# Rebalancing the decoder-layer schedule: weight residues and residual scaling on the Pool engine, value-projection banks, and the order of work at the attention-to-cross-attention hand-over

A Trainium2 kernel in raw Bass, reviewed for correctness before it was run.

## The reference

~~~python
import numpy as np
import jax
import jax.numpy as jnp
def _softmax(x, axis=-1):
    return jax.nn.softmax(x, axis=axis)
def _gelu(x):
    return jax.nn.gelu(x, approximate=True)
def _silu(x):
    return jax.nn.silu(x)
def _sigmoid(x):
    return jax.nn.sigmoid(x)
def _layernorm(x, axis=-1, eps=1e-05):
    m = jnp.mean(x, axis=axis, keepdims=True)
    v = jnp.var(x, axis=axis, keepdims=True)
    return (x - m) / jnp.sqrt(v + eps)
def _scatter_add(tgt, idx, src, axis=0):
    return tgt.at[idx].add(src)
def _segment_sum(src, seg, n):
    return jax.ops.segment_sum(src, seg, n)
kernel_name = 'mk_decoder_preln_d1_seqx_r8_86183f'
def setup_inputs(seed: int=0):
    np.random.seed(seed)
    _w = jnp.asarray
    def _rec_inputs():
        import jax
        import jax.numpy as jnp
        _rk = jax.random.key(seed)
        x = 7.22e-05 + 1 * jax.random.normal(jax.random.fold_in(_rk, 1), (8, 128, 512), jnp.float32)
        _lenS = 128 - jax.random.randint(jax.random.fold_in(_rk, 7), (8,), 0, max(1, 128 // 4) + 1, jnp.int32)
        _lenS2 = 128 - jax.random.randint(jax.random.fold_in(_rk, 8), (8,), 0, max(1, 128 // 4) + 1, jnp.int32)
        _ctx_4096P = jax.random.normal(jax.random.fold_in(_rk, 11), (8, 16, 512), jnp.float32)
        _ctx_4096c = jax.random.dirichlet(jax.random.fold_in(_rk, 511), 0.3 * jnp.ones((16,), jnp.float32), (8, 128))
        _ctx_4096t = jnp.einsum('bsk,bkd->bsd', _ctx_4096c, _ctx_4096P)
        _ctx_4096t = _ctx_4096t * jax.lax.rsqrt(jnp.mean(jnp.square(_ctx_4096t)) + 1e-12) * 0.953939
        ctx_4096 = 4.13588e-05 + 0.999923 * (_ctx_4096t + 0.3 * jax.random.normal(jax.random.fold_in(_rk, 611), (8, 128, 512), jnp.float32))
        _validS = jnp.arange(128)[None, :] < _lenS[:, None]
        _validS2 = jnp.arange(128)[None, :] < _lenS2[:, None]
        _causal = jnp.tril(jnp.ones((128, 128), dtype=bool))
        mask_BxSxS2_bk0 = jnp.logical_not(jnp.broadcast_to(_validS2[:, None, :], (8, 128, 128)))
        return (x, ctx_4096, mask_BxSxS2_bk0)
    x, ctx_4096, mask_BxSxS2_bk0 = _rec_inputs()
    def _L0_attn_setup():
        import jax, jax.numpy as jnp
        import numpy as np
        from jax import lax
        BLOCK_LEN = 128
        NEG_INF = -1000000000.0
        key = jax.random.key(seed)
        ks = jax.random.split(key, 8)
        N, L, Dm = (2, 1024, 512)
        W, H, dh = (128, 16, 64)
        s = lambda fan: 1.0 / np.sqrt(fan)
        return {'inputs': jax.random.normal(ks[0], (N, L, Dm), jnp.float32), 'conv_w': jax.random.normal(ks[1], (3, Dm, 3 * W), jnp.float32) * s(3 * Dm), 'conv_b': jnp.zeros((3 * W,), jnp.float32), 'wq': jax.random.normal(ks[2], (W, H, dh), jnp.float32) * s(W), 'bq': jnp.zeros((H, dh), jnp.float32), 'wk': jax.random.normal(ks[3], (W, H, dh), jnp.float32) * s(W), 'bk': jnp.zeros((H, dh), jnp.float32), 'wv': jax.random.normal(ks[4], (W, H, dh), jnp.float32) * s(W), 'bv': jnp.zeros((H, dh), jnp.float32), 'wo': jax.random.normal(ks[5], (H, dh, W), jnp.float32) * s(H * dh), 'bo': jnp.zeros((W,), jnp.float32), 'proj_w': jax.random.normal(ks[6], (W, Dm), jnp.float32) * s(W), 'proj_b': jnp.zeros((Dm,), jnp.float32)}
    _L0_attn_all = _L0_attn_setup()
    _L0_attn_in = {k: v for k, v in _L0_attn_all.items() if k in ('conv_w', 'conv_b', 'wq', 'bq', 'wk', 'bk', 'wv', 'bv', 'wo', 'bo', 'proj_w', 'proj_b')}
    del _L0_attn_all
    def _L0_xattn_setup():
        import jax, jax.numpy as jnp
        import numpy as np
        B, LQ, LK, D, H, DH = (2, 128, 128, 512, 32, 128)
        EPS = 1e-05
        def _rmsnorm(x, weight):
            var = jnp.mean(jnp.square(x), axis=-1, keepdims=True)
            return x * jax.lax.rsqrt(var + EPS) * weight
        key = jax.random.key(seed)
        ks = jax.random.split(key, 8)
        scale = 0.02
        return {'hidden_states': jax.random.normal(ks[0], (B, LQ, D), jnp.float32), 'key_value_states': jax.random.normal(ks[1], (B, LK, D), jnp.float32), 'attention_mask': jax.random.randint(ks[2], (B, LQ, LK), 0, 2) > 0, 'position_bias': jax.random.normal(ks[3], (H, LQ, LK), jnp.float32), 'ln_weight': jnp.ones((D,), jnp.float32), 'w_q': jax.random.normal(ks[4], (H * DH, D), jnp.float32) * scale, 'w_k': jax.random.normal(ks[5], (H * DH, D), jnp.float32) * scale, 'w_v': jax.random.normal(ks[6], (H * DH, D), jnp.float32) * scale, 'w_out': jax.random.normal(ks[7], (D, H * DH), jnp.float32) * scale}
    _L0_xattn_all = _L0_xattn_setup()
    _L0_xattn_in = {k: v for k, v in _L0_xattn_all.items() if k in ('position_bias', 'ln_weight', 'w_q', 'w_k', 'w_v', 'w_out')}
    del _L0_xattn_all
    def _L0_ffn_setup():
        import jax, jax.numpy as jnp
        import numpy as np
        ALPHA = 32
        R = 16
        SCALING = ALPHA / R
        key = jax.random.key(seed)
        k1, k2, k3, k4 = jax.random.split(key, 4)
        B_, S, D = (4, 256, 512)
        H, r, O = (8, R, 512)
        x = jax.random.normal(k1, (B_, S, D), dtype=jnp.float32)
        A = jax.random.normal(k2, (H, r, D), dtype=jnp.float32) * 0.02
        Bm = jax.random.normal(k3, (H, O, r), dtype=jnp.float32) * 0.02
        Wr = jax.random.normal(k4, (H, D), dtype=jnp.float32) * 0.02
        br = jnp.zeros((H,), dtype=jnp.float32)
        return {'x': x, 'A': A, 'B': Bm, 'Wr': Wr, 'br': br}
    _L0_ffn_all = _L0_ffn_setup()
    _L0_ffn_in = {k: v for k, v in _L0_ffn_all.items() if k in ('A', 'B', 'Wr', 'br')}
    del _L0_ffn_all
    return {'x': x, 'ctx_4096': ctx_4096, 'mask_BxSxS2_bk0': mask_BxSxS2_bk0, 'L0_attn_conv_w': _L0_attn_in['conv_w'], 'L0_attn_conv_b': _L0_attn_in['conv_b'], 'L0_attn_wq': _L0_attn_in['wq'], 'L0_attn_bq': _L0_attn_in['bq'], 'L0_attn_wk': _L0_attn_in['wk'], 'L0_attn_bk': _L0_attn_in['bk'], 'L0_attn_wv': _L0_attn_in['wv'], 'L0_attn_bv': _L0_attn_in['bv'], 'L0_attn_wo': _L0_attn_in['wo'], 'L0_attn_bo': _L0_attn_in['bo'], 'L0_attn_proj_w': _L0_attn_in['proj_w'], 'L0_attn_proj_b': _L0_attn_in['proj_b'], 'L0_xattn_position_bias': _L0_xattn_in['position_bias'], 'L0_xattn_ln_weight': _L0_xattn_in['ln_weight'], 'L0_xattn_w_q': _L0_xattn_in['w_q'], 'L0_xattn_w_k': _L0_xattn_in['w_k'], 'L0_xattn_w_v': _L0_xattn_in['w_v'], 'L0_xattn_w_out': _L0_xattn_in['w_out'], 'L0_ffn_A': _L0_ffn_in['A'], 'L0_ffn_B': _L0_ffn_in['B'], 'L0_ffn_Wr': _L0_ffn_in['Wr'], 'L0_ffn_br': _L0_ffn_in['br']}
def reference(x, ctx_4096, mask_BxSxS2_bk0, L0_attn_conv_w, L0_attn_conv_b, L0_attn_wq, L0_attn_bq, L0_attn_wk, L0_attn_bk, L0_attn_wv, L0_attn_bv, L0_attn_wo, L0_attn_bo, L0_attn_proj_w, L0_attn_proj_b, L0_xattn_position_bias, L0_xattn_ln_weight, L0_xattn_w_q, L0_xattn_w_k, L0_xattn_w_v, L0_xattn_w_out, L0_ffn_A, L0_ffn_B, L0_ffn_Wr, L0_ffn_br):
    import jax
    import jax.numpy as jnp
    def _L0_attn_ref(inputs, conv_w, conv_b, wq, bq, wk, bk, wv, bv, wo, bo, proj_w, proj_b):
        import jax, jax.numpy as jnp
        import numpy as np
        from jax import lax
        BLOCK_LEN = 128
        NEG_INF = -1000000000.0
        N, L, Dm = inputs.shape
        x = lax.conv_general_dilated(inputs, conv_w, window_strides=(1,), padding='SAME', dimension_numbers=('NWC', 'WIO', 'NWC')) + conv_b
        q, k, v = jnp.split(x, 3, axis=-1)
        W_ = q.shape[-1]
        nb = L // BLOCK_LEN
        q = q.reshape(N * nb, BLOCK_LEN, W_)
        k = k.reshape(N * nb, BLOCK_LEN, W_)
        v = v.reshape(N * nb, BLOCK_LEN, W_)
        dh = wq.shape[-1]
        qh = jnp.einsum('btd,dhe->bthe', q, wq) + bq
        kh = jnp.einsum('btd,dhe->bthe', k, wk) + bk
        vh = jnp.einsum('btd,dhe->bthe', v, wv) + bv
        scale = 1.0 / jnp.sqrt(jnp.asarray(dh, qh.dtype))
        scores = jnp.einsum('bqhe,bkhe->bhqk', qh * scale, kh)
        causal = jnp.tril(jnp.ones((BLOCK_LEN, BLOCK_LEN), bool))
        scores = jnp.where(causal, scores, NEG_INF)
        p = jax.nn.softmax(scores, axis=-1)
        o = jnp.einsum('bhqk,bkhe->bqhe', p, vh)
        o = jnp.einsum('bqhe,hed->bqd', o, wo) + bo
        o = o.reshape(N, L, W_)
        return o @ proj_w + proj_b
    def _L0_xattn_ref(hidden_states, key_value_states, attention_mask, position_bias, ln_weight, w_q, w_k, w_v, w_out):
        import jax, jax.numpy as jnp
        import numpy as np
        B, LQ, LK, D, H, DH = (2, 128, 128, 512, 32, 128)
        EPS = 1e-05
        def _rmsnorm(x, weight):
            var = jnp.mean(jnp.square(x), axis=-1, keepdims=True)
            return x * jax.lax.rsqrt(var + EPS) * weight
        x = _rmsnorm(hidden_states, ln_weight)
        b, lq, _ = x.shape
        lk = key_value_states.shape[1]
        h_q = (x @ w_q.T).reshape(b, lq, H, DH)
        h_k = (key_value_states @ w_k.T).reshape(b, lk, H, DH)
        h_v = (key_value_states @ w_v.T).reshape(b, lk, H, DH)
        score = jnp.einsum('bqhd,bkhd->bhqk', h_q, h_k)
        score = score + position_bias[None]
        m = attention_mask[:, None]
        score = jnp.where(m, score, -jnp.inf)
        score = jax.nn.softmax(score, axis=-1)
        score = jnp.where(m, score, 0.0)
        attn = jnp.einsum('bhqk,bkhd->bqhd', score, h_v).reshape(b, lq, H * DH)
        out = attn @ w_out.T
        return hidden_states + out
    def _L0_ffn_ref(x, A, B, Wr, br):
        import jax, jax.numpy as jnp
        import numpy as np
        ALPHA = 32
        R = 16
        SCALING = ALPHA / R
        H = A.shape[0]
        router_logits = jnp.einsum('bsd,hd->bsh', x, Wr) + br
        scores = H * jax.nn.softmax(router_logits, axis=-1)
        low = jnp.einsum('bsd,hrd->bshr', x, A)
        out = jnp.einsum('bshr,hor,bsh->bso', low, B, scores)
        return SCALING * out
    x = x + _L0_attn_ref(_layernorm(x, axis=-1), L0_attn_conv_w, L0_attn_conv_b, L0_attn_wq, L0_attn_bq, L0_attn_wk, L0_attn_bk, L0_attn_wv, L0_attn_bv, L0_attn_wo, L0_attn_bo, L0_attn_proj_w, L0_attn_proj_b)
    x = x + _L0_xattn_ref(_layernorm(x, axis=-1), ctx_4096, mask_BxSxS2_bk0, L0_xattn_position_bias, L0_xattn_ln_weight, L0_xattn_w_q, L0_xattn_w_k, L0_xattn_w_v, L0_xattn_w_out)
    x = x + _L0_ffn_ref(_layernorm(x, axis=-1), L0_ffn_A, L0_ffn_B, L0_ffn_Wr, L0_ffn_br)
    return x
_drawn_inputs = setup_inputs
def setup_inputs(seed=0):
    import zlib
    import numpy as np
    out = dict(_drawn_inputs(seed))
    spreads = {'L0_attn_conv_b': (0.0, 0.1),
     'L0_attn_bq': (0.0, 0.42),
     'L0_attn_bk': (0.0, 0.8),
     'L0_attn_bv': (0.0, 0.1),
     'L0_attn_bo': (0.0, 0.1),
     'L0_attn_proj_b': (0.0, 0.1),
     'L0_xattn_ln_weight': (1.0, 0.2),
     'L0_ffn_br': (0.0, 0.434)}
    factors = {}
    for name, (base, spread) in spreads.items():
        noise = np.random.default_rng([zlib.crc32(name.encode()), seed]).standard_normal(out[name].shape)
        drawn = base * np.exp(spread * noise) if base else spread * noise
        out[name] = jnp.asarray(drawn.astype(out[name].dtype))
    for name, factor in factors.items():
        out[name] = (out[name] * factor).astype(out[name].dtype)
    return out
~~~

## The kernel before

This version passed the check below.

Parts that the change does not touch are left out, as marked.

~~~python
from contextlib import ExitStack
import concourse.bass as bass
from concourse import mybir
F32 = mybir.dt.float32
F32R = mybir.dt.float32r
BF16 = mybir.dt.bfloat16
I32 = mybir.dt.int32
U8 = mybir.dt.uint8
ALU = mybir.AluOpType
ACT = mybir.ActivationFunctionType
AX_X = mybir.AxisListType.X
P = 128
B = 8
D = 512
KT = D // P
TOK = B * P
HALF = TOK // 2
HB = B // 2
PAIRS = 8
ITEMS = 2 * PAIRS
XH = 32
GROUP = 4
GROUPS = XH // GROUP
E = 8
R = 16
PROJ_I = 10
PAD = P + 2
CONV = 3
CC = 3 * P
EPS = 1e-5
NEG = -1e9
MASKED = -1e30
BIG = 3e38
RING = 4
N_CONV = CONV * KT
WO_AT, PROJ_AT, CTX_AT = 6, 8, 9
G0 = CTX_AT + 2 * KT
PER_GROUP = 4 * GROUP
SLOT = {"v": [0, 1, 2, 3], "q": [4, 6, 9, 12], "k": [5, 7, 10, 13], "o": [8, 11, 14, 15]}
FIRST_SPLITS = [(8, 11), (11, 14), (14, 16)]
ORDER = sorted((i, m, h) for m, s in SLOT.items() for h, i in enumerate(s))
def decoder_layer(nc, x, ctx_t, mask, conv_w, conv_b, wq, wk, wv, bq, bk, bv, wo, bo, proj_w, proj_b,
                  pos, lnw, xq, xk, xv, xo, aw, bw, br, out):
    with ExitStack() as ctx:
        def sb(name, shape, dt=F32):
            return ctx.enter_context(nc.sbuf_tensor(name, shape, dt))
        def sem(name):
            return ctx.enter_context(nc.semaphore(name))
# ... lines 49 to 101 left out
        lmx = sb("lmx", [P, HB])
        lsum = sb("lsum", [P, HB])
        lr = sb("lr", [P, HB])
        scw = sb("scw", [P, HB, E])
        bank = [ctx.enter_context(nc.psum_tensor(f"bank{i}", [P, 512], F32)) for i in range(8)]
        S2, T2, PVB, J0, J1, Y = bank[0:2], bank[2:4], bank[4], bank[5], bank[6], bank[7]
        OB, SX, TX = bank[0:4], bank[4], bank[7]
        CB = [bank[2], bank[3], bank[4], bank[0], bank[1], bank[7]]
        LOW, ROUTE, GT, FB = [J0, bank[2]], [J1, bank[3]], [bank[4], bank[0]], [J0, J1, bank[7], bank[4]]
        VB = [bank[2], bank[3], J0, J1]
        XB = [bank[0], bank[1], bank[0], bank[1]] + bank[0:4]
        TURN = [J0, J1] * 2 + [bank[0], bank[1]] * 2
        PJ = [J0, J1, J0, J1, bank[2], bank[3], bank[4], bank[7]]
        x_ld = [sem(f"x_ld{n}") for n in range(2)]
        cst_ld, mask_ld, lnw_ld = sem("cst_ld"), sem("mask_ld"), sem("lnw_ld")
        w_ld = [sem(f"w_ld{i}") for i in range(RING)]
        pb_ld = [sem(f"pb_ld{h}") for h in range(GROUP)]
        w_hi, w_lo = sem("w_hi"), sem("w_lo")
        tap_ld = [sem(f"tap_ld{t}") for t in range(CONV)]
        tap_hi, tap_lo = sem("tap_hi"), sem("tap_lo")
        id_rdy, cz_rdy, pads_rdy, projb_add, mask_rdy, any_rdy = (
            sem("id_rdy"), sem("cz_rdy"), sem("pads_rdy"), sem("projb_add"), sem("mask_rdy"), sem("any_rdy"))
        xn_rdy, tp_mm, xt_hi, xt_lo, h_rdy, st_rdy = (
            sem("xn_rdy"), sem("tp_mm"), sem("xt_hi"), sem("xt_lo"), sem("h_rdy"), sem("st_rdy"))
        cv_mm, cv_hi, cv_lo = sem("cv_mm"), sem("cv_hi"), sem("cv_lo")
        qh_mm, kh_mm, qh_sb, kh_sb = sem("qh_mm"), sem("kh_mm"), sem("qh_sb"), sem("kh_sb")
        va_mm, va_even, va_odd = sem("va_mm"), sem("va_even"), sem("va_odd")
# ... lines 129 to 163 left out
        xw = {"q": xq, "k": xk, "v": xv, "o": xo}
        def slot_of(pos):
            return pos % RING
        def group_item(j):
            _, m, h = ORDER[j]
            return m, h, w_r[m][:, 0, h, :], w_r[m][:, 1, h, :]
        def pos_v(first, h):
            return pos[bass.ds(first + h, 1), :, :].rearrange("a q k -> (a q) k")
        block = ctx.enter_context(nc.Block())
        @block.sync
        def _(sp):
            def load_static(pos, src, cols):
                if pos >= RING:
                    sp.wait_ge(w_lo, pos - RING + 1)
                dst = ring[:, slot_of(pos), 0:cols]
                if len(src.shape) == 3:
                    dst = dst.rearrange("p (j c) -> p j c", j=src.shape[1])
                sp.dma_start(dst, src).then_inc(w_ld[slot_of(pos)], 16)
            xv_ = x.rearrange("b t d -> t b d")
            sp.dma_start(acc[:, 0:HB, :], xv_[:, 0:HB, :]).then_inc(x_ld[0], 16)
# ... lines 184 to 193 left out
            with sp.Fori(0, GROUPS - 1) as g:
                for j in range(PER_GROUP):
                    m, h, _, _ = group_item(j)
                    if m == "q":
                        sp.wait_ge(bm_rdy, 8 * g + 4 + h + 1)
                        sp.dma_start(pb[:, h, :], pos_v((g + 1) * GROUP, h)).then_inc(pb_ld[h], 16)
                    pos = G0 + PER_GROUP + j
                    sp.wait_ge(w_lo, PER_GROUP * g + pos - RING + 1)
                    src = xw[m][bass.ds((g + 1) * GROUP + h, 1), :, :].rearrange("a p c -> (a p) c")
                    sp.dma_start(ring[:, slot_of(pos), :], src).then_inc(w_ld[slot_of(pos)], 16)
            for b in range(B):
                sp.wait_ge(f_add, b + 1)
# ... lines 206 to 208 left out
        def _(pool):
            def split_hi(pos, dst, cols):
                pool.wait_ge(w_ld[slot_of(pos)], 16 * (pos // RING + 1))
                nc.gpsimd.tensor_copy(dst, ring[:, slot_of(pos), 0:cols]).then_inc(w_hi, 1)
            nc.gpsimd.memset(ident[:], 0.0).then_inc(cz_rdy, 1)
            nc.gpsimd.memset(causal[:], 0.0).then_inc(cz_rdy, 1)
            nc.gpsimd.memset(xpad_r[:, :, :, :, 0:PAD:PAD - 1].bitcast(F32)
                             .rearrange("p s k b t -> p (s k b) t"), 0.0).then_inc(pads_rdy, 1)
            pool.wait_ge(cz_rdy, 2)
            nc.gpsimd.affine_select(out=ident[:], in_=ident[:], compare_op=ALU.not_equal, fill=1.0, base=0,
                                    pattern=[[-1, P]], channel_multiplier=1).then_inc(id_rdy, 1)
            nc.gpsimd.affine_select(out=causal[:], in_=causal[:], compare_op=ALU.is_ge, fill=NEG, base=0,
                                    pattern=[[-1, P]], channel_multiplier=1).then_inc(id_rdy, 1)
            for p_ in range(WO_AT + 2):
                _, hi, _, cols = staged[p_]
                split_hi(p_, hi, cols)
            pool.wait_ge(cst_ld, 16 * N_CST)
            pool.wait_ge(xn_rdy, B)
            for b in range(B):
                nc.gpsimd.tensor_tensor(acc[:, b, :], acc[:, b, :], projb_b, ALU.add).then_inc(projb_add, 1)
            pool.wait_ge(mask_ld, 16)
            nc.gpsimd.tensor_scalar(maskb[:, :, :], mask_u[:, :, :], 1.0, -MASKED, ALU.subtract, ALU.mult)\
                .then_inc(mask_rdy, 1)
            def bias_mask(c, q):
                h, n = q % GROUP, q // GROUP % 2
                pool.wait_ge(pb_ld[h], 16 * c[1] + 16)
                nc.gpsimd.tensor_tensor(bm[:, q % 2, :, :], maskb[:, HB * n:HB * n + HB, :],
                                        pb[:, h, :].unsqueeze(1).broadcast_to((P, HB, P)), ALU.add)\
                    .then_inc(bm_rdy, 1)
            pool.wait_ge(cv_mm, 6)
            for i in range(ITEMS):
                pool.wait_ge(s_rcp, 2 * i + 1)
                t = sc[:, i % 2, 0, :, :]
                nc.gpsimd.tensor_tensor(t, t, rinv[:, 0:HB].unsqueeze(2).broadcast_to((P, HB, P)), ALU.mult)\
                    .then_inc(s_even, 1)
                if PROJ_AT + i < G0:
                    _, hi, _, cols = staged[PROJ_AT + i]
                    split_hi(PROJ_AT + i, hi, cols)
            pool.wait_ge(mask_rdy, 1)
            pool.wait_ge(projb_add, B)
            bias_mask((0, 0), 0)
            for b in range(B):
                pool.wait_ge(h_rdy, b + 1)
                nc.gpsimd.tensor_scalar(acc[:, b, :], acc[:, b, :], r1[:, b:b + 1], mr[:, b:b + 1],
                                        ALU.mult, ALU.subtract).then_inc(xo_add, 1)
            pool.wait_ge(xn_rdy, 2 * B)
            bias_mask((1, 0), 1)
            def group(g, last):
                for q in range(1, 9):
                    c = 8 * g + q
                    if not last or q < 7:
                        pool.wait_ge(xs_max, 4 * c)
                        bias_mask((c + 1, g + (q + 1) // 8), (q + 1) % 8)
            with pool.Fori(0, GROUPS - 1) as g:
                group(g, False)
            group(GROUPS - 1, True)
        @block.scalar
        def _(act):
            def split_hi(pos):
                act.wait_ge(w_ld[slot_of(pos)], 16 * (pos // RING + 1))
                nc.scalar.activation(group_item(pos - G0)[2], ring[:, slot_of(pos), :], ACT.Copy).then_inc(w_hi, 1)
            def tile_hi(b):
                act.wait_ge(tp_mm, b + 1)
                nc.scalar.activation(xpad_r[:, 0, :, b, 1:1 + P],
                                     bank[b % 2][:, :].rearrange("p (k t) -> p k t", k=KT), ACT.Copy)\
                    .then_inc(xt_hi, 1)
            for t in range(CONV):
# ... lines 276 to 283 left out
            for dst, src in small:
                act.dma_start(dst, src).then_inc(cst_ld, 16)
            act.dma_start(lnw_b, lnw.partition_broadcast(P)).then_inc(lnw_ld, 16)
            act.dma_start(mask_u[:, :, :], mask.rearrange("b q k -> q b k")).then_inc(mask_ld, 16)
# ... lines 288 to 301 left out
            def kh_out(i):
                act.wait_ge(kh_mm, i + 1)
                nc.scalar.activation(kt_[:], J1[:, :], ACT.Identity, bias=bks[:, i % PAIRS:i % PAIRS + 1])\
                    .then_inc(kh_sb, 1)
            def pt_out(i):
                act.wait_ge(t_mm, i)
                nc.scalar.copy(pt[:, 0, :], T2[0][:, :]).then_inc(pt_even, 1)
            def row_norm(b):
                if b % HB == 0:
# ... lines 311 to 313 left out
                nc.scalar.activation(hb[b % HB], acc[:, b, :], ACT.Identity, bias=mu[:, b:b + 1],
                                     scale=u1[:, b:b + 1]).then_inc(h_rdy, 1)
            def value(b):
                act.wait_ge(xv_mm, b + 1)
                nc.scalar.copy(vals[:, 0, b, :], (J0, J1)[b % 2][:, :]).then_inc(xv_sb, 1)
            def xtile_hi(b):
                act.wait_ge(tp_mm, B + b + 1)
# ... lines 321 to 325 left out
            for i in range(ITEMS + 2):
# ... lines 327 to 348 left out
                if i == ITEMS:
                    act.wait_ge(xv_mm, 1)
                    nc.scalar.copy(vals[:, 0, 0, :], J0[:, :]).then_inc(xv_sb, 1)
                if 1 <= i <= ITEMS:
                    act.wait_ge(pv_mm, i)
                    p_ = (i - 1) % PAIRS
                    nc.scalar.activation(ot_r[:, (i - 1) % 2, 0, :], PVB[:, :], ACT.Identity,
                                         bias=bvs[:, p_:p_ + 1]).then_inc(o_hi, 1)
                if i % PAIRS == 0 and i < ITEMS:
                    for m in range(0, B, 2):
                        act.wait_ge(va_mm, i + m + 1)
                        nc.scalar.copy(va[:, m // 2, 0:D], VB[m % 4][:, :]).then_inc(va_even, 1)
                if i in (ITEMS - 2, ITEMS - 1):
                    act.wait_ge(kh_mm, ITEMS)
                    for s in range(2):
                        split_hi(G0 + 2 * (i - ITEMS + 2) + s)
            def first_quarters_split(a, z):
                act.wait_ge(wo_mm, ITEMS)
                for j in range(a, z):
                    split_hi(G0 + j)
            value(1)
            row_norm(2)
            row_norm(3)
            first_quarters_split(4, 8)
            value(2)
            xtile_hi(0)
            xtile_hi(1)
            value(3)
            xtile_hi(2)
            xtile_hi(3)
            def quarter(c, q, back, front):
                if front:
                    act.wait_ge(xq_mm, c + 1)
                    nc.scalar.copy(qt[:], J0[:, :]).then_inc(xq_sb, 1)
                if back:
                    act.wait_ge(xt_mm, c)
                    nc.scalar.copy(pt[:, 0, :], TX[:, :]).then_inc(xp_sb, 1)
                if front:
                    act.wait_ge(xk_mm, c + 1)
                    nc.scalar.copy(kt_[:], J1[:, :]).then_inc(xk_sb, 1)
                if isinstance(c, int) and c == 1:
                    for b in range(HB, B):
                        xtile_hi(b)
# ... lines 392 to 394 left out
                if front:
# ... lines 396 to 400 left out
                    if front != "last":
                        act.wait_ge(xv_mm, c + 5)
                        u = (q // GROUP + 1) % 2
                        nc.scalar.copy(vals[:, u, q % GROUP, :], J0[:, :]).then_inc(xv_sb, 1)
            quarter(0, 0, False, True)
            first_quarters_split(*FIRST_SPLITS[0])
# ... lines 407 to 415 left out
            def atile(b):
                act.wait_ge(tp_mm, 2 * B + b + 1)
                nc.scalar.copy(vals[:, 0, b % HB, :], TURN[b][:, :]).then_inc(xt_hi, 1)
            def gates(n):
                act.wait_ge(lg_rdy, n + 1)
                nc.scalar.activation(lg[:, :, :], lg[:, :, :], ACT.Exp).then_inc(lg_exp, 1)
            def turned(n):
                act.wait_ge(gt_mm, n + 1)
                if n:
                    act.wait_ge(f_mm, HB)
                nc.scalar.copy(kt_[:], GT[n][:, :]).then_inc(gt_sb, 1)
            for q in range(1, 9):
                quarter(8 * (GROUPS - 1) + q, q, True, False if q == 8 else "last" if q >= 4 else True)
# ... lines 429 to 438 left out
        def _(dve):
            done = [0]
            def link(ins):
                done[0] += 1
                ins.then_inc(dve_seq, 1)
                dve.wait_ge(dve_seq, done[0])
            def split_lo(pos, base, hi, lo, cols):
                dve.wait_ge(w_hi, base + pos + 1)
                nc.vector.tensor_tensor(lo, ring[:, slot_of(pos), 0:cols], hi.bitcast(F32), ALU.subtract)\
                    .then_inc(w_lo, 1)
            def split_static(a, z):
                for p_ in range(a, z):
# ... lines 451 to 456 left out
            def rsqrt(cols):
# ... lines 458 to 460 left out
                for _ in range(3):
                    link(nc.vector.tensor_tensor(t, r, r, ALU.mult))
                    link(nc.vector.scalar_tensor_tensor(t, t, -0.5, v, ALU.mult, ALU.mult))
                    link(nc.vector.scalar_tensor_tensor(r, t, 1.5, r, ALU.add, ALU.mult))
            def stats(b):
                nc.vector.bn_stats(st[:, b, :], acc[:, b, :]).then_inc(st_rdy, 1)
            def moments(n, turn=1):
# ... lines 468 to 473 left out
                rsqrt(cols)
            def centre(dst, b):
                return nc.vector.tensor_scalar(dst, acc[:, b, :], mv[:, b, 0:1], rs[:, b:b + 1],
                                               ALU.subtract, ALU.mult)
            def tile_lo(k, dst, hi, src):
                dve.wait_ge(xt_hi, k + 1)
                src = src[:, :].rearrange("p (k t) -> p k t", k=KT)
                nc.vector.tensor_tensor(dst, src, hi.bitcast(F32), ALU.subtract).then_inc(xt_lo, 1)
            def norm_tile(b):
                if b >= 2:
# ... lines 484 to 491 left out
            def conv_rest(j):
# ... lines 493 to 495 left out
                nc.vector.scalar_tensor_tensor(qkv_r[:, 1, m, t], CB[j][:, :], cb[:, m:m + 1],
                                               qkv_r[:, 0, m, t].bitcast(F32), ALU.add, ALU.subtract)\
                    .then_inc(cv_lo, 1)
            dve.wait_ge(pads_rdy, 1)
            dve.wait_ge(x_ld[0], 16)
# ... lines 501 to 531 left out
            def qh_out(i):
                dve.wait_ge(qh_mm, i + 1)
                nc.vector.tensor_scalar(qt[:], J0[:, :], bqs[:, i % PAIRS:i % PAIRS + 1], 0.125,
                                        ALU.add, ALU.mult).then_inc(qh_sb, 1)
            def group_rest(a, z):
                split_static(G0 + a, G0 + z)
            def project_add(b):
                dve.wait_ge(pj_mm, b + 1)
                nc.vector.tensor_tensor(acc[:, b, :], acc[:, b, :], PJ[b][:, :], ALU.add).then_inc(pj_add, 1)
            def rms(n):
                cols = slice(HB * n, HB * n + HB)
# ... lines 543 to 553 left out
            def row_out(b):
# ... lines 555 to 558 left out
                nc.vector.tensor_tensor(hb[j], hb[j], lnw_b, ALU.mult).then_inc(xn_rdy, 1)
            def xtile_rest(b):
                t = slice(b * P, (b + 1) * P)
                tile_lo(B + b, xt_r[:, 1, :, t], xt_r[:, 0, :, t], XB[b])
# ... lines 563 to 572 left out
            for i in range(ITEMS + 2):
# ... lines 574 to 586 left out
                if i < ITEMS:
                    for e in range(2):
                        k = slice(4 * e, 4 * e + 4)
                        dve.wait_ge(s_exp, 8 * i + 4 * e + 4)
                        nc.vector.reciprocal(rinv[:, k], sums[:, i % 2, k]).then_inc(s_rcp, 1)
                        if e:
                            dve.wait_ge(s_rcp, 2 * i + 2)
                            t = sc[:, i % 2, 1, :, :]
                            nc.vector.tensor_tensor(t, t, rinv[:, k].unsqueeze(2).broadcast_to((P, HB, P)),
                                                    ALU.mult).then_inc(s_norm, 1)
                        if e == 0 and 1 <= i <= G0 - PROJ_AT:
                            split_static(PROJ_AT + i - 1, PROJ_AT + i)
                        if PROJ_I + 2 <= i < PROJ_I + 4:
                            row = 2 * (i - PROJ_I - 2) + e
                            dve.wait_ge(pj_add, row + 1)
                            stats(row)
                        if i == ITEMS - 1:
                            group_rest(e, e + 1)
                if i == ITEMS:
                    moments(0)
                    rms(0)
                if i - 2 in (PAIRS - 1, ITEMS - 1):
                    n = (i - 2) // PAIRS
                    t = slice(n * HALF, (n + 1) * HALF)
                    dve.wait_ge(y_hi, n + 1)
                    nc.vector.scalar_tensor_tensor(yt_r[:, 1, t], Y[:, :], bos[:, 0:1],
                                                   yt_r[:, 0, t].bitcast(F32), ALU.add, ALU.subtract)\
                        .then_inc(y_lo, 1)
                if 1 <= i <= ITEMS:
                    p_, u = (i - 1) % PAIRS, (i - 1) % 2
                    dve.wait_ge(o_hi, i)
                    nc.vector.scalar_tensor_tensor(ot_r[:, u, 1, :], PVB[:, :], bvs[:, p_:p_ + 1],
                                                   ot_r[:, u, 0, :].bitcast(F32), ALU.add, ALU.subtract)\
                        .then_inc(o_lo, 1)
                if i % PAIRS == 0 and i < ITEMS:
                    for m in range(1, B, 2):
                        dve.wait_ge(va_mm, i + m + 1)
                        nc.vector.tensor_copy(va[:, m // 2, D:2 * D], VB[m % 4][:, :]).then_inc(va_odd, 1)
                if i in (PROJ_I, PROJ_I + 1):
                    project_add(2 * (i - PROJ_I))
                    project_add(2 * (i - PROJ_I) + 1)
                if i == ITEMS - 1:
                    group_rest(2, GROUP)
                if i == ITEMS:
                    row_out(0)
                    row_out(1)
            row_out(2)
            row_out(3)
            group_rest(4, 8)
            for b in range(HB):
                xtile_rest(b)
                project_add(HB + b)
                dve.wait_ge(pj_add, HB + b + 1)
                stats(HB + b)
            def quarter(c, q, back, front):
                if back:
                    dve.wait_ge(xo_hi, c)
                    nc.vector.tensor_tensor(r_o[:, 1, :], TX[:, :], r_o[:, 0, :].bitcast(F32), ALU.subtract)\
                        .then_inc(xo_lo, 1)
                if front:
                    n = q // GROUP % 2
                    dve.wait_ge(xs_mm, c + 1)
                    dve.wait_ge(bm_rdy, c + 1)
# ... lines 650 to 662 left out
            def add_out(c, n):
# ... lines 664 to 666 left out
                for b in range(HB):
                    if last and n == 1:
                        dve.wait_ge(xo_mm, c + b)
                    a = acc[:, HB * n + b, :]
                    nc.vector.tensor_tensor(a, a, OB[b][:, :], ALU.add).then_inc(xo_add, 1)
                    if last:
                        dve.wait_ge(xo_add, B * GROUPS + HB * n + b + 1)
                        stats(HB * n + b)
            def group(g):
                base = PER_GROUP * g
                def split(m, s):
                    j = SLOT[m][s]
                    pos = G0 + PER_GROUP + j
                    _, _, hi, low = group_item(j)
                    dve.wait_ge(w_ld[slot_of(pos)], 16 * (pos // RING + 1) + PER_GROUP // RING * 16 * g)
                    nc.vector.tensor_copy(hi, ring[:, slot_of(pos), :]).then_inc(w_hi, 1)
                    split_lo(pos, base, hi, low, D)
                for q in range(1, 9):
                    c = 8 * g + q
                    h = q - GROUP
                    if q == 4:
                        dve.wait_ge(xv_mm, c + 4)
                        for s in range(GROUP):
                            split("v", s)
                    quarter(c, q, True, True)
                    if 4 <= q < 8:
                        dve.wait_ge(xk_mm, c + 1)
                        split("q", h)
                        split("k", h)
                    if q % GROUP == 0:
                        add_out(c, q // GROUP - 1)
                    if 5 <= q:
                        dve.wait_ge(xo_mm, c)
                        split("o", h - 1)
                    if isinstance(g, int) and q < len(FIRST_SPLITS):
                        group_rest(*FIRST_SPLITS[q])
            moments(1)
            quarter(0, 0, False, True)
            rms(1)
            group_rest(*FIRST_SPLITS[0])
            for b in range(HB, B):
                row_out(b)
            for b in range(HB, B):
                xtile_rest(b)
            group(0)
            with dve.Fori(1, GROUPS - 1) as g:
                group(g)
            def centre_half(n):
                moments(n, 2)
# ... lines 716 to 720 left out
            def route(n):
# ... lines 722 to 725 left out
                nc.vector.tensor_tensor(lg[:, :, :], lg[:, :, :], lmx[:].unsqueeze(2).broadcast_to((P, HB, E)),
                                        ALU.subtract).then_inc(lg_rdy, 1)
                dve.wait_ge(lg_exp, n + 1)
                link(nc.vector.tensor_reduce(lsum[:], lg[:, :, :], AX_X, ALU.add))
# ... lines 730 to 757 left out
        def _(pe):
            def three(dst, a, w, first=True, last=True):
                nc.tensor.matmul(dst, a(0), w(0), start=first, stop=False)
                nc.tensor.matmul(dst, a(1), w(0), start=False, stop=False)
                return nc.tensor.matmul(dst, a(0), w(1), start=False, stop=last)
            def tile_turn(k, src, dst):
                pe.wait_ge(xn_rdy, k + 1)
                for kt in range(KT):
# ... lines 766 to 791 left out
            for m in range(2):
                for j in range(N_CONV):
                    conv(1, m, j)
            def xvalues(dst, b):
                for kt in range(KT):
                    ins = three(dst, lambda s: ct_r[:, s, kt, b * P:(b + 1) * P],
                                lambda s: w_r["v"][:, s, kt, :], kt == 0, kt == KT - 1)
                ins.then_inc(xv_mm, 1)
            def project(b):
                three(PJ[b][:, :], lambda s: yt_r[:, s, b * P:(b + 1) * P], lambda s: proj_r[:, s, :])\
                    .then_inc(pj_mm, 1)
            def head_proj(i, m, dst, done):
                n, p_ = divmod(i, PAIRS)
                three(dst, lambda s: wqkv_r[:, s, m, p_ * P:(p_ + 1) * P],
                      lambda s: qkv_r[:, s, m, n * HALF:(n + 1) * HALF]).then_inc(done, 1)
            pe.wait_ge(cv_lo, 2)
            pe.wait_ge(w_lo, WO_AT)
            head_proj(0, 0, J0[:, :], qh_mm)
            head_proj(0, 1, J1[:, :], kh_mm)
            for j in range(N_CONV):
                conv(1, 2, j)
            pe.wait_ge(cv_lo, 5)
            for i in range(ITEMS + 2):
                if i < ITEMS:
                    pe.wait_ge(qh_sb, i + 1)
                    pe.wait_ge(kh_sb, i + 1)
                    if i:
                        pe.wait_ge(s_max, 8 * i)
                    for b in range(HB):
                        for e in range(2):
                            t, h = slice(b * P, (b + 1) * P), slice(64 * e, 64 * e + 64)
                            ins = nc.tensor.matmul(S2[e][:, t], qt[h, t], kt_[h, t], start=True, stop=True)
                    ins.then_inc(s_mm, 1)
                if 1 <= i <= ITEMS:
                    for e in range(2):
                        if i % PAIRS == 1:
                            pe.wait_ge((va_even, va_odd)[e], HB * (i // PAIRS + 1))
                        pe.wait_ge((s_even, s_norm)[e], i)
                        for b in range(HB):
                            ins = nc.tensor.transpose(T2[e][:, b * P:(b + 1) * P], sc[:, (i - 1) % 2, e, b, :], ident[:])
                    ins.then_inc(t_mm, 1)
                if i + 1 < ITEMS:
                    if i in (PROJ_I + 1, PROJ_I + 2):
                        pe.wait_ge(pj_add, 2 * (i - PROJ_I))
                    if i == 1:
                        pe.wait_ge(cv_lo, 6)
                    if i >= 1:
                        pe.wait_ge(va_even, HB * ((i - 1) // PAIRS + 1))
                        pe.wait_ge(va_odd, HB * ((i - 1) // PAIRS + 1))
                    head_proj(i + 1, 0, J0[:, :], qh_mm)
                    head_proj(i + 1, 1, J1[:, :], kh_mm)
                if i >= 2:
                    p_, u = (i - 2) % PAIRS, i % 2
                    pe.wait_ge(o_lo, i - 1)
                    if i == 2:
                        pe.wait_ge(w_lo, WO_AT + 2)
                    if i - 2 == PAIRS:
                        pe.wait_ge(y_lo, 1)
                    three(Y[:, :], lambda s: wo_r[:, s, p_ * P:(p_ + 1) * P], lambda s: ot_r[:, u, s, :],
                          p_ == 0, p_ == PAIRS - 1).then_inc(wo_mm, 1)
                if i == ITEMS:
                    pe.wait_ge(w_lo, G0 + GROUP)
                    xvalues(J0[:, :], 0)
                if 1 <= i <= ITEMS:
                    p_ = (i - 1) % PAIRS
                    pe.wait_ge(pt_even, i)
                    pe.wait_ge(pt_odd, i)
                    for b in range(HB):
                        for e in range(2):
                            ins = nc.tensor.matmul(PVB[64 * e:64 * e + 64, b * P:(b + 1) * P],
                                                   va[:, b, p_ * P + 64 * e:p_ * P + 64 * e + 64],
                                                   pt[:, e, b * P:(b + 1) * P], start=True, stop=True)
                    ins.then_inc(pv_mm, 1)
                if i % PAIRS == 0 and i < ITEMS:
                    n = i // PAIRS
                    for m in range(B):
                        if m in (2, 3):
                            pe.wait_ge((qh_sb, kh_sb)[m - 2], i + 2)
                        elif m >= 4:
                            pe.wait_ge((va_even, va_odd)[m % 2], HB * n + m // 2 - 1)
                        b = HB * n + m // 2
                        three(VB[m % 4][:, :], lambda s: qkv_r[:, s, 2, b * P:(b + 1) * P],
                              lambda s: wqkv_r[:, s, 2, m % 2 * D:(m % 2 + 1) * D]).then_inc(va_mm, 1)
                if i == ITEMS:
                    xvalues(J1[:, :], 1)
                if i in (PROJ_I, PROJ_I + 1):
                    if i == PROJ_I:
                        pe.wait_ge(y_lo, 1)
                        pe.wait_ge(w_lo, PROJ_AT + 1)
                    for m in range(2):
                        pe.wait_ge((qh_sb, kh_sb)[m], i + 2)
                        project(2 * (i - PROJ_I) + m)
            def second_turn(b):
                tile_turn(B + b, hb[b % HB], XB[b])
            pe.wait_ge(xv_sb, 1)
            xvalues(J0[:, :], 2)
            pe.wait_ge(y_lo, 2)
            for b in range(HB, B):
                project(b)
            second_turn(0)
            second_turn(1)
            pe.wait_ge(xv_sb, 2)
            xvalues(J1[:, :], 3)
            for b in (2, 3):
                pe.wait_ge(xt_lo, B + b - 1)
                second_turn(b)
            def xproj(dst, m, h, n):
                src = xt_r if m == "q" else ct_r
                for kt in range(KT):
                    ins = three(dst, lambda s: w_r[m][:, s, h, kt * P:(kt + 1) * P],
                                lambda s: src[:, s, kt, n * HALF:(n + 1) * HALF], kt == 0, kt == KT - 1)
                return ins
            def quarter(g, q, back, front):
                c = 8 * g + q
                h, n = q % GROUP, q // GROUP % 2
                hp, np_ = (q - 1) % GROUP, (q - 1) // GROUP % 2
                at = PER_GROUP * g + G0 + PER_GROUP * (q // 8)
                if front:
                    if n == 0:
                        pe.wait_ge(w_lo, at + SLOT["q"][h] + 1)
                    if front != "last" or q == GROUP:
                        pe.wait_ge(xv_sb, c + 4)
                    if front == "last" and q == 7:
                        pe.wait_ge(xt_hi, 2 * B + 2)
                    xproj(J0[:, :], "q", h, n).then_inc(xq_mm, 1)
                if back:
                    pe.wait_ge(xs_norm, c)
# ... lines 919 to 921 left out
                if front:
                    if n == 0:
                        pe.wait_ge(w_lo, at + SLOT["k"][h] + 1)
                    xproj(J1[:, :], "k", h, n).then_inc(xk_mm, 1)
                if isinstance(c, int) and c == 1:
                    for b in range(HB, B):
                        second_turn(b)
                if back and not front:
                    router(0)
                    low_rank(0, range(2))
                if back:
                    pe.wait_ge(xp_sb, c)
                    for b in range(HB):
                        t = slice(b * P, (b + 1) * P)
                        ins = nc.tensor.matmul(TX[:, t], vals[:, np_, b, hp * P:(hp + 1) * P], pt[:, 0, t],
                                               start=True, stop=True)
                    ins.then_inc(xpv_mm, 1)
                if front:
                    pe.wait_ge(xq_sb, c + 1)
                    pe.wait_ge(xk_sb, c + 1)
                    for b in range(HB):
                        t = slice(b * P, (b + 1) * P)
                        ins = nc.tensor.matmul(SX[:, t], qt[:, t], kt_[:, t], start=True, stop=True)
                    ins.then_inc(xs_mm, 1)
                    if front != "last":
                        if q == GROUP:
                            pe.wait_ge(w_lo, at + PER_GROUP + GROUP)
                        xvalues(J0[:, :], HB * (1 - n) + h)
                    elif q in (6, 7):
                        adapter_turn(2 * q - 12)
                        adapter_turn(2 * q - 11)
                if back and not front:
                    low_rank(0, range(2, HB))
                if back:
                    if q <= GROUP:
                        pe.wait_ge(w_lo, at + SLOT["o"][hp] + 1)
                    if hp == 0:
                        pe.wait_ge(xo_add, B * g + B + HB * (q // GROUP))
                    if isinstance(c, int) and c == 1:
                        pe.wait_ge(xt_lo, 2 * B)
                    pe.wait_ge(xo_lo, c)
                    for b in range(HB):
                        ins = three(OB[b][:, :], lambda s: r_o[:, s, b * P:(b + 1) * P],
                                    lambda s: w_r["o"][:, s, hp, :], hp == 0, hp == GROUP - 1)
                        if b == HB - 1 or not front:
                            ins.then_inc(xo_mm, 1)
            pe.wait_ge(xt_lo, B + HB)
            pe.wait_ge(pj_add, B)
            quarter(0, 0, False, True)
            for q in range(1, 9):
                quarter(0, q, True, True)
            with pe.Fori(1, GROUPS - 1) as g:
                for q in range(1, 9):
                    quarter(g, q, True, True)
            def adapter_turn(b):
                tile_turn(2 * B + b, hb[b % HB], TURN[b])
            def low_rank(n, rows):
# ... lines 979 to 1012 left out
N_CST = 9
def kernel(**inputs):
# ... lines 1015 to 1045 left out
    for name, v in layout.items():
        v = _np.ascontiguousarray(v)
        arrays[f"in_{name}"] = v
        args.append(nc.dram_tensor(f"in_{name}", v.shape, _mybir.dt.from_np(v.dtype), kind="ExternalInput").ap())
    args.append(nc.dram_tensor("out_x", (B, P, D), _mybir.dt.float32, kind="ExternalOutput").ap())
# ... lines 1051 to 1054 left out
~~~

## The change

The change shortens the hand-over between self-attention and cross-attention. Pool takes the low-part subtraction of the first four value weights from the Vector engine. It also postpones the second half of the residual scaling into the first cross-attention group. The first value projection spreads over six PSUM banks so that the PE waits less for evacuation. Transposes of the normalised rows now precede the last projections, and several PE waits move to the point where their bank is really reused.

~~~diff
--- before.py
+++ after.py
@@ -107,9 +107,9 @@
         S2, T2, PVB, J0, J1, Y = bank[0:2], bank[2:4], bank[4], bank[5], bank[6], bank[7]
         OB, SX, TX = bank[0:4], bank[4], bank[7]
         CB = [bank[2], bank[3], bank[4], bank[0], bank[1], bank[7]]
         LOW, ROUTE, GT, FB = [J0, bank[2]], [J1, bank[3]], [bank[4], bank[0]], [J0, J1, bank[7], bank[4]]
-        VB = [bank[2], bank[3], J0, J1]
+        VB = [[bank[2], bank[3], bank[4], bank[7], J0, J1, bank[2], bank[3]], [bank[2], bank[3], J0, J1] * 2]
         XB = [bank[0], bank[1], bank[0], bank[1]] + bank[0:4]
         TURN = [J0, J1] * 2 + [bank[0], bank[1]] * 2
         PJ = [J0, J1, J0, J1, bank[2], bank[3], bank[4], bank[7]]
         x_ld = [sem(f"x_ld{n}") for n in range(2)]
@@ -243,26 +243,38 @@
                     .then_inc(s_even, 1)
                 if PROJ_AT + i < G0:
                     _, hi, _, cols = staged[PROJ_AT + i]
                     split_hi(PROJ_AT + i, hi, cols)
+                if i >= ITEMS - 2:
+                    for h in range(2 * (i - ITEMS + 2), 2 * (i - ITEMS + 2) + 2):
+                        pos = G0 + h
+                        _, _, hi, lo = group_item(h)
+                        pool.wait_ge(w_hi, pos + 1)
+                        nc.gpsimd.tensor_tensor(lo, ring[:, slot_of(pos), :], hi.bitcast(F32), ALU.subtract)\
+                            .then_inc(w_lo, 1)
             pool.wait_ge(mask_rdy, 1)
             pool.wait_ge(projb_add, B)
             bias_mask((0, 0), 0)
-            for b in range(B):
+            def residual(b):
                 pool.wait_ge(h_rdy, b + 1)
                 nc.gpsimd.tensor_scalar(acc[:, b, :], acc[:, b, :], r1[:, b:b + 1], mr[:, b:b + 1],
                                         ALU.mult, ALU.subtract).then_inc(xo_add, 1)
+            for b in range(HB):
+                residual(b)
             pool.wait_ge(xn_rdy, 2 * B)
             bias_mask((1, 0), 1)
-            def group(g, last):
+            def group(g, first, last):
                 for q in range(1, 9):
                     c = 8 * g + q
                     if not last or q < 7:
                         pool.wait_ge(xs_max, 4 * c)
                         bias_mask((c + 1, g + (q + 1) // 8), (q + 1) % 8)
-            with pool.Fori(0, GROUPS - 1) as g:
-                group(g, False)
-            group(GROUPS - 1, True)
+                    if first and q <= HB:
+                        residual(HB + q - 1)
+            group(0, True, False)
+            with pool.Fori(1, GROUPS - 1) as g:
+                group(g, False, False)
+            group(GROUPS - 1, False, True)
         @block.scalar
         def _(act):
             def split_hi(pos):
                 act.wait_ge(w_ld[slot_of(pos)], 16 * (pos // RING + 1))
@@ -356,9 +368,9 @@
                                          bias=bvs[:, p_:p_ + 1]).then_inc(o_hi, 1)
                 if i % PAIRS == 0 and i < ITEMS:
                     for m in range(0, B, 2):
                         act.wait_ge(va_mm, i + m + 1)
-                        nc.scalar.copy(va[:, m // 2, 0:D], VB[m % 4][:, :]).then_inc(va_even, 1)
+                        nc.scalar.copy(va[:, m // 2, 0:D], VB[i // PAIRS][m][:, :]).then_inc(va_even, 1)
                 if i in (ITEMS - 2, ITEMS - 1):
                     act.wait_ge(kh_mm, ITEMS)
                     for s in range(2):
                         split_hi(G0 + 2 * (i - ITEMS + 2) + s)
@@ -368,15 +380,16 @@
                     split_hi(G0 + j)
             value(1)
             row_norm(2)
             row_norm(3)
-            first_quarters_split(4, 8)
-            value(2)
             xtile_hi(0)
             xtile_hi(1)
-            value(3)
+            first_quarters_split(4, 6)
+            value(2)
             xtile_hi(2)
             xtile_hi(3)
+            value(3)
+            first_quarters_split(6, 8)
             def quarter(c, q, back, front):
                 if front:
                     act.wait_ge(xq_mm, c + 1)
                     nc.scalar.copy(qt[:], J0[:, :]).then_inc(xq_sb, 1)
@@ -595,14 +608,12 @@
                             nc.vector.tensor_tensor(t, t, rinv[:, k].unsqueeze(2).broadcast_to((P, HB, P)),
                                                     ALU.mult).then_inc(s_norm, 1)
                         if e == 0 and 1 <= i <= G0 - PROJ_AT:
                             split_static(PROJ_AT + i - 1, PROJ_AT + i)
-                        if PROJ_I + 2 <= i < PROJ_I + 4:
-                            row = 2 * (i - PROJ_I - 2) + e
+                        if e == 0 and ITEMS - HB <= i:
+                            row = i - ITEMS + HB
                             dve.wait_ge(pj_add, row + 1)
                             stats(row)
-                        if i == ITEMS - 1:
-                            group_rest(e, e + 1)
                 if i == ITEMS:
                     moments(0)
                     rms(0)
                 if i - 2 in (PAIRS - 1, ITEMS - 1):
@@ -620,25 +631,30 @@
                         .then_inc(o_lo, 1)
                 if i % PAIRS == 0 and i < ITEMS:
                     for m in range(1, B, 2):
                         dve.wait_ge(va_mm, i + m + 1)
-                        nc.vector.tensor_copy(va[:, m // 2, D:2 * D], VB[m % 4][:, :]).then_inc(va_odd, 1)
+                        nc.vector.tensor_copy(va[:, m // 2, D:2 * D], VB[i // PAIRS][m][:, :]).then_inc(va_odd, 1)
                 if i in (PROJ_I, PROJ_I + 1):
                     project_add(2 * (i - PROJ_I))
                     project_add(2 * (i - PROJ_I) + 1)
-                if i == ITEMS - 1:
-                    group_rest(2, GROUP)
                 if i == ITEMS:
                     row_out(0)
                     row_out(1)
+            def end_row(b):
+                project_add(b)
+                dve.wait_ge(pj_add, b + 1)
+                stats(b)
             row_out(2)
             row_out(3)
-            group_rest(4, 8)
-            for b in range(HB):
-                xtile_rest(b)
-                project_add(HB + b)
-                dve.wait_ge(pj_add, HB + b + 1)
-                stats(HB + b)
+            xtile_rest(0)
+            xtile_rest(1)
+            dve.wait_ge(w_lo, G0 + GROUP)
+            group_rest(4, 6)
+            end_row(4)
+            xtile_rest(2)
+            xtile_rest(3)
+            for b in range(5, B):
+                end_row(b)
             def quarter(c, q, back, front):
                 if back:
                     dve.wait_ge(xo_hi, c)
                     nc.vector.tensor_tensor(r_o[:, 1, :], TX[:, :], r_o[:, 0, :].bitcast(F32), ALU.subtract)\
@@ -693,15 +709,18 @@
                         dve.wait_ge(xk_mm, c + 1)
                         split("q", h)
                         split("k", h)
                     if q % GROUP == 0:
+                        if isinstance(g, int) and q == GROUP:
+                            dve.wait_ge(xo_add, HB)
                         add_out(c, q // GROUP - 1)
                     if 5 <= q:
                         dve.wait_ge(xo_mm, c)
                         split("o", h - 1)
                     if isinstance(g, int) and q < len(FIRST_SPLITS):
                         group_rest(*FIRST_SPLITS[q])
             moments(1)
+            group_rest(6, 8)
             quarter(0, 0, False, True)
             rms(1)
             group_rest(*FIRST_SPLITS[0])
             for b in range(HB, B):
@@ -832,10 +851,8 @@
                     ins.then_inc(t_mm, 1)
                 if i + 1 < ITEMS:
                     if i in (PROJ_I + 1, PROJ_I + 2):
                         pe.wait_ge(pj_add, 2 * (i - PROJ_I))
-                    if i == 1:
-                        pe.wait_ge(cv_lo, 6)
                     if i >= 1:
                         pe.wait_ge(va_even, HB * ((i - 1) // PAIRS + 1))
                         pe.wait_ge(va_odd, HB * ((i - 1) // PAIRS + 1))
                     head_proj(i + 1, 0, J0[:, :], qh_mm)
@@ -864,14 +881,17 @@
                     ins.then_inc(pv_mm, 1)
                 if i % PAIRS == 0 and i < ITEMS:
                     n = i // PAIRS
                     for m in range(B):
-                        if m in (2, 3):
-                            pe.wait_ge((qh_sb, kh_sb)[m - 2], i + 2)
-                        elif m >= 4:
-                            pe.wait_ge((va_even, va_odd)[m % 2], HB * n + m // 2 - 1)
+                        dst = VB[n][m]
+                        if dst is bank[7]:
+                            pe.wait_ge(cv_lo, 6)
+                        if dst in VB[n][:m]:
+                            pe.wait_ge((va_even, va_odd)[m % 2], HB * n + VB[n].index(dst) // 2 + 1)
+                        elif dst in (J0, J1):
+                            pe.wait_ge((qh_sb, kh_sb)[m % 2], i + 2)
                         b = HB * n + m // 2
-                        three(VB[m % 4][:, :], lambda s: qkv_r[:, s, 2, b * P:(b + 1) * P],
+                        three(dst[:, :], lambda s: qkv_r[:, s, 2, b * P:(b + 1) * P],
                               lambda s: wqkv_r[:, s, 2, m % 2 * D:(m % 2 + 1) * D]).then_inc(va_mm, 1)
                 if i == ITEMS:
                     xvalues(J1[:, :], 1)
                 if i in (PROJ_I, PROJ_I + 1):
@@ -884,18 +904,18 @@
             def second_turn(b):
                 tile_turn(B + b, hb[b % HB], XB[b])
             pe.wait_ge(xv_sb, 1)
             xvalues(J0[:, :], 2)
+            second_turn(0)
+            second_turn(1)
             pe.wait_ge(y_lo, 2)
             for b in range(HB, B):
                 project(b)
-            second_turn(0)
-            second_turn(1)
-            pe.wait_ge(xv_sb, 2)
-            xvalues(J1[:, :], 3)
             for b in (2, 3):
                 pe.wait_ge(xt_lo, B + b - 1)
                 second_turn(b)
+            pe.wait_ge(xv_sb, 2)
+            xvalues(J1[:, :], 3)
             def xproj(dst, m, h, n):
                 src = xt_r if m == "q" else ct_r
                 for kt in range(KT):
                     ins = three(dst, lambda s: w_r[m][:, s, h, kt * P:(kt + 1) * P],
@@ -938,8 +958,10 @@
                     ins.then_inc(xpv_mm, 1)
                 if front:
                     pe.wait_ge(xq_sb, c + 1)
                     pe.wait_ge(xk_sb, c + 1)
+                    if isinstance(c, int) and c == 0:
+                        pe.wait_ge(pj_add, B)
                     for b in range(HB):
                         t = slice(b * P, (b + 1) * P)
                         ins = nc.tensor.matmul(SX[:, t], qt[:, t], kt_[:, t], start=True, stop=True)
                     ins.then_inc(xs_mm, 1)
@@ -954,9 +976,9 @@
                     low_rank(0, range(2, HB))
                 if back:
                     if q <= GROUP:
                         pe.wait_ge(w_lo, at + SLOT["o"][hp] + 1)
-                    if hp == 0:
+                    if hp == 0 and not (isinstance(c, int) and c == 1):
                         pe.wait_ge(xo_add, B * g + B + HB * (q // GROUP))
                     if isinstance(c, int) and c == 1:
                         pe.wait_ge(xt_lo, 2 * B)
                     pe.wait_ge(xo_lo, c)
@@ -965,9 +987,8 @@
                                     lambda s: w_r["o"][:, s, hp, :], hp == 0, hp == GROUP - 1)
                         if b == HB - 1 or not front:
                             ins.then_inc(xo_mm, 1)
             pe.wait_ge(xt_lo, B + HB)
-            pe.wait_ge(pj_add, B)
             quarter(0, 0, False, True)
             for q in range(1, 9):
                 quarter(0, q, True, True)
             with pe.Fori(1, GROUPS - 1) as g:
~~~

## The check

The check is the build for the chip, then a run in the instruction-level simulator with its race detector on. The run must end, and the outputs must be finite and agree with the reference within bounds. The ways it can end:

A. it passes
B. a data race: two accesses to the same memory (SBUF, PSUM or DRAM) that nothing orders, a PSUM bank conflict among them
C. a semaphore race: a wait that different increments can meet, or an increment or clear that is not ordered with a wait and can change what the wait sees
D. deadlock or hang: instructions wait on each other for ever, whether the build finds the cycle, the simulator stops, or the run times out
E. NaN or inf turns up in an output or on the way
F. wrong values: finite, but they differ from the reference by more than the check allows
G. a read of memory that was never written or still holds another tile's data, or an access out of bounds
H. the build refuses the kernel: no space, an operand or instruction that the hardware rules do not allow, or a check of the builder such as low-precision accumulation
I. the chip stops the program with an error

## The review, before the run

**`w_lo`, now raised by two engines.** G0 = 9 + 8 = 17. The Vector engine splits positions 8..16 at items 1..9, so `w_lo` stands at 17. Pool raises it to 18..21 at items 14 and 15, after `pool.wait_ge(s_rcp, 2 * i + 1)`, which follows the Vector engine's item 9. The Vector engine's 22nd increment sits behind `dve.wait_ge(w_lo, G0 + GROUP)`. The three runs are therefore ordered. PE's wait for 21 and the ring reloads of 21..24 (waits 18..21) have one meaning each.

Pool reads `hi` and the ring slot after `pool.wait_ge(w_hi, pos + 1)`. ACT's `split_hi` supplies this after the load and after `kh_mm` reaches 16. No cycle: Pool has already issued `s_even` for the item when it blocks, and ACT's split needs only `head_proj(15)`, which PE issues at i = 14.

**`VB`, first half.**
- Banks 2, 3 and 4 are free after `cv_lo` 5. Bank 7 waits for `cv_lo` 6.
- J0 and J1 (m = 4, 5) wait for `qh_sb` and `kh_sb` 2.
- m = 6, 7 return to banks 2 and 3 and wait for `va_even` and `va_odd` 0 // 2 + 1 = 1 and 1 // 2 + 1 = 1, which are the right copies.
- Transposes, `PVB` and `Y` reuse these banks after `va_even` and `va_odd` reach 4 at i = 1.

**`VB`, second half.** The formula gives 5, 5, 6, 6, as the old one did.

**`cv_lo` 6 moved from i = 1 to i = 0.** This hangs only if `conv_rest(5)` or its ACT half comes after the value copies of item 0. The visible code after those copies holds neither. In the item loop the left-out code stands before them, so a placement there at item 1 or later would hang.

**`xo_add`, Pool and Vector engine.** `add_out` at c = 4 touches rows 0..3. `dve.wait_ge(xo_add, HB)` can be met only by Pool's first four increments, since the Vector engine has made none yet. Pool's residuals 6 and 7 may overlap the Vector engine's four increments. PE's next wait, at q = 5, asks for 8 + 4 = 12, the whole sum available. The next four come from `add_out` at c = 8, behind PE's `xo_mm`. Rows 4..7 are thus scaled before they are added to. Dropping PE's wait at c = 1 loses nothing, because its banks are covered by `pj_add` 8 and `xt_lo` 16.

**Tail order.** `second_turn(0)` writes bank 0 after `xn_rdy` 9. That follows the Vector engine's wait for all 128 `s_exp`, so the scores have been read. Projections 4..7 use banks 2, 3, 4, 7, freed by `pt_even`, `pt_odd`, `o_lo` 16 and `y_lo` 2. `second_turn(2)` and `second_turn(3)` wait for `xt_lo` 9 and 10.

ACT's order and the Vector engine's order (tiles 0–1, splits 4–5, row 4, tiles 2–3, rows 5–7, splits 6–7) match PE's without a cycle. `SX` is bank 4, also `PJ[6]`, and the moved `pe.wait_ge(pj_add, B)` stands directly before it. `xproj` before that uses only J0 and J1, guarded by `xv_sb` 4.

**Pool loop.** Group 0 is unrolled, the loop runs 1..6, and group 7 follows. `bm_rdy` and `pb_ld` counts are unchanged. `residual(4..7)` wait on `h_rdy` 5..8, which depends on no later Pool work.

**Statistics.** Rows 0..3 now fall at items 12..15, one each, before `moments(0)` at 16. Rows 4..7 precede `moments(1)`.

**Numerics.** The Pool subtraction has the same operands and output as the Vector one. Pool already wrote the rounded format.

**Least trust.** `xtile_hi(0)` may now write `xt_r` while `project(4..7)` still reads `yt_r` and `proj_r`. This is safe unless they share memory. Sizes suggest that `xt_r` reuses the dead `xpad_r` and that `proj_r` with `ct_r` reuses the conv taps. The allocations are not shown. The early `cv_lo` 6 wait comes second.

Chances: A 79%, B 6%, C 5%, D 5%, E 0.5%, F 2%, G 0.5%, H 1.5%, I 0.5%.

Forecast: A

## The result

The version passed the check.

## Which parts matter

Each of these was run through the same check:

- the change without its part at lines 633 to 837 (from `row_out(2)`) of the kernel before: deadlocked ("DeadlockException: Deadlock detected! / simulate(): machine quiescent with 20 timeline(s) still parked — deadlock: /   core 0 I-112: parked on SemWait { wait: SyncWait { sync_type: semaphore, id: 114, ant_name: Some("w_lo"), wait_mode: sem_ge_imm, wait_value: Some(24), wait_reg: None }, receive_overhead_ns: 0 }")
- the change without its part at lines 898 to 969 (from `def xproj(dst, m, h, n):`) of the kernel before: deadlocked ("DeadlockException: Deadlock detected! / simulate(): machine quiescent with 43 timeline(s) still parked — deadlock: /   core 0 I-112: parked on SemWait { wait: SyncWait { sync_type: semaphore, id: 114, ant_name: Some("w_lo"), wait_mode: sem_ge_imm, wait_value: Some(24), wait_reg: None }, receive_overhead_ns: 0 }")

## Why

The two runs with a part left out both stop with `w_lo` short of 24. Position 17 is `G0`, so 24 means that position 23, the seventh item of the first group, has had its low part written. `load_static` asks for 24 before it loads position 27 (27 - 4 + 1), so the parked instruction fits that load. The message does not name the engine.

**Vector engine's tail.** Placed in code order, the passing version runs:
- ACT: `xtile_hi(0)`, `xtile_hi(1)`, `first_quarters_split(4, 6)`, `value(2)`, `xtile_hi(2)`, `xtile_hi(3)`, `value(3)`, `first_quarters_split(6, 8)`.
- Vector engine: tiles 0 and 1, `group_rest(4, 6)`, `end_row(4)`, tiles 2 and 3, rows 5 to 7, then `moments(1)` and `group_rest(6, 8)`.
- PE: `second_turn(0)`, `second_turn(1)`, projections, then `second_turn(2)` and `second_turn(3)` behind `xt_lo` 9 and 10.

With the Vector engine's part left out, `group_rest(4, 8)` again stands before `xtile_rest(0)`. At position 23 it waits for `w_hi` 24. ACT gives that increment only after `xtile_hi(2)`, which waits for `tp_mm` 11. PE gives that only after `xt_lo` 9, which comes from `xtile_rest(0)`, later in the Vector engine's own code. `w_lo` stops at 23, which leaves the wait for 24 in the message unmet.

**PE's part from line 898.** By its line numbers this part holds the re-inserted `xvalues(J1[:, :], 3)`, while the deletion at the old place lies above 898 and stays. Without it that projection is never issued and `xv_mm` ends at 3. ACT stands at `value(3)`, waiting for 4, with `first_quarters_split(6, 8)` behind it. PE goes on to the first quarter and waits for `xv_sb` 4, which only `value(3)` can give. `w_hi` and `w_lo` both stop at 23, so the same load parks.

**PE's dropped wait.** The same part removes the wait for `xo_add` 8 at c = 1, and the code needs that removal. Pool's `residual(4)` and `residual(5)` follow `xs_max` 4 and 8, but `residual(6)` follows `xs_max` 12. That needs the scores of quarter 2, which PE issues after the output projection at c = 1. With the wait kept, `xo_add` would stop at 6 (not run by itself).

The data stay ordered. Rows 0 to 3 are guarded by `dve.wait_ge(xo_add, HB)`. Rows 4 to 7 are guarded through PE's wait for 12 at q = 5, which is the whole sum available: eight residuals and four additions.

**`w_lo` from two engines.** The Vector engine's first 17 increments end at item 9. Pool's four follow `s_rcp` 29 and 31. `dve.wait_ge(w_lo, G0 + GROUP)` holds back the next one. The code shown gives the same order by another path: `xtile_rest(0)`, just before that line, needs `xtile_hi(0)` and so PE's `second_turn(0)`, which stands after PE's own wait for 21 (the line was not removed by itself).

**Value banks.** Bank 7 waits for `cv_lo` 6, J0 and J1 for the second `qh_sb` and `kh_sb`, and the second use of banks 2 and 3 for the first even and odd copy. Had the reuse index been wrong, a projection could have overwritten a bank before its copy (not run).

**`SX`.** It is bank 4, as is `PJ[6]`. `pe.wait_ge(pj_add, B)` now stands directly before the first scores, and the `xproj` calls before it write only J0 and J1.

The evidence does not settle which of the smaller guards are strictly needed, since no run removed one alone. The sharing of SBUF among the left-out allocations is covered only by the clean run.

## On a chip

The pass does not show that the new schedule is faster on a chip. The GPSIMD reference in the Trainium skill puts two-input elementwise work there at about twice the Vector engine's time, and says that Vector instructions with two SBUF inputs contend with Pool for the shared SBUF interface. Nothing shown settles whether Pool's subtraction on a chip gives the same low parts as the Vector engine's.

## The review in hindsight

The forecast of A was right. The deciding step was the tail: "tiles 0–1, splits 4–5, row 4, tiles 2–3, rows 5–7, splits 6–7) match PE's without a cycle". The run with the Vector engine's old tail shows that its old order hangs beside the new ACT and PE orders, though the review did not write out the chain of `w_hi` 24 behind `tp_mm` 11 behind `xt_lo` 9.

One step was thin. "Dropping PE's wait at c = 1 loses nothing, because its banks are covered by `pj_add` 8 and `xt_lo` 16" is true, but it treats the wait as merely spare. Pool's new place for `residual(6)`, behind `xs_max` 12, makes that wait impossible to meet, so dropping it is required. The remark that `h_rdy` 5..8 "depends on no later Pool work" is not at fault, but the review did not follow the residuals' other wait, `xs_max`, through PE's scores.

The two places of least trust, the shared SBUF and the earlier `cv_lo` 6, raised nothing in the run.

## What to carry to other kernels

When work moves within one engine's stream, write the new order of every engine that feeds or drains it side by side, and follow each wait to the instruction that meets it. Here the new ACT and PE orders hung beside the Vector engine's old one, although the whole passes; the other run hung because the cut lost `xvalues(J1[:, :], 3)` altogether. When a producer is postponed, look at every wait on its total: one that used to be harmless may now sit ahead of the work that the producer needs. When a second engine starts to raise a semaphore, check that each awaited value can be reached by one set of increments only.
